# A change to a kernel

A Trainium2 kernel in Tile for eight cores. Each change is traced through the code before it is run; then its result is given, and at the end why.

## The inputs

From the reference program:

~~~python
kernel_name = 'mk_macaron_d1_jaxref_r8_0dc3fc'
~~~

The reference program's inputs, by name, type and shape, before any split over the cores:

~~~text
L0_attn_hidden_states: bfloat16 [16, 256, 128]
L0_attn_Wq: bfloat16 [128, 128]
L0_attn_Wk: bfloat16 [128, 128]
L0_attn_Wv: bfloat16 [128, 128]
L0_attn_Wo: bfloat16 [128, 128]
L0_ffn_gate_w: bfloat16 [8, 128]
L0_ffn_expert_bias: bfloat16 [8]
L0_ffn_w1: bfloat16 [8, 128, 352]
L0_ffn_w2: bfloat16 [8, 352, 128]
L0_ffn_w3: bfloat16 [8, 128, 352]
~~~

## The kernel

This version passes the check below.

~~~python
import numpy as np
import ml_dtypes
import concourse.tile as tile
import concourse.bass as bass
from concourse import mybir
from concourse.masks import make_identity
BF = mybir.dt.bfloat16
F32 = mybir.dt.float32
ACTF = mybir.ActivationFunctionType
ALU = mybir.AluOpType
AX = mybir.AxisListType
NE, D, HID = 8, 128, 352
KC = (128, 128, 96)
EPS = 1e-5
def input_shard_spec():
    return {"L0_attn_hidden_states": (("core_a", "core_b", "hbm"), None, None)}
def hid_cols(w, k):
    return w[:, k:256:2] if k < 2 else w[:, 256:352]
def kernel(tc, ins, outs):
    nc = tc.nc
    x_d = ins["L0_attn_hidden_states"]
    out = outs[0]
    V, S, G, T = nc.vector, nc.scalar, nc.gpsimd, nc.tensor
    mask_np = np.zeros((128, 4), np.float32)
    for p in range(128):
        mask_np[p, (p % 32) // 8] = 1.0
    mask_d = nc.inline_tensor(mask_np, name="headmask")
    with tc.sbuf_pool(name="const", bufs=1) as cp, tc.sbuf_pool(name="work", bufs=1) as wp, \
            tc.psum_pool(name="misc", bufs=1) as mp:
        xb = cp.tile([128, 4, D], BF, name="xb")
        nc.sync.dma_start(out=xb[:].rearrange("p (b c) d -> p b c d", b=2),
                          in_=x_d.rearrange("b (p c) d -> p b c d", c=2))
        gate = cp.tile([8, D], BF, name="gate")
        nc.scalar.dma_start(out=gate[:], in_=ins["L0_ffn_gate_w"][:, :])
        bias = cp.tile([128, NE], BF, name="bias")
        nc.scalar.dma_start(out=bias[:], in_=ins["L0_ffn_expert_bias"].rearrange("(o e) -> o e", o=1).to_broadcast([128, NE]))
        w1 = cp.tile([128, NE, HID], BF, name="w1")
        w3 = cp.tile([128, NE, HID], BF, name="w3")
        w2 = cp.tile([128, NE, 3, D], BF, name="w2")
        for lo, hi in ((0, 1), (1, 2), (2, 4), (4, 6), (6, 8)):
            for t, nm in ((w1, "L0_ffn_w1"), (w3, "L0_ffn_w3")):
                nc.sync.dma_start(out=t[:, lo:hi, :], in_=ins[nm][lo:hi, :, :].rearrange("e d h -> d e h"))
            nc.sync.dma_start(out=w2[:, lo:hi, 0:2, :],
                              in_=ins["L0_ffn_w2"][lo:hi, 0:256, :].rearrange("e (p k) d -> p e k d", k=2))
            nc.sync.dma_start(out=w2[0:96, lo:hi, 2, :],
                              in_=ins["L0_ffn_w2"][lo:hi, 256:352, :].rearrange("e p d -> p e d"))
        wqkvo = cp.tile([128, 4, D], BF, name="wqkvo")
        for i, nm in enumerate(("Wq", "Wk", "Wv", "Wo")):
            nc.sync.dma_start(out=wqkvo[:, i, :], in_=ins["L0_attn_" + nm][:, :])
        hmask = cp.tile([128, 4], F32, name="hmask")
        nc.scalar.dma_start(out=hmask[:], in_=mask_d[:, :])
        ident = cp.tile([128, 128], BF, name="ident")
        make_identity(nc, ident[:])
        vaug = cp.tile([128, 4, 16, 9], BF, name="vaug")
        G.memset(vaug[:, :, :, 8:9], 1.0)
        epst = cp.tile([128, 1], F32, name="epst")
        G.memset(epst[:], EPS)
        gT = cp.tile([128, NE], BF, name="gT")
        ps = mp.tile([128, 512], BF, name="ps", tag="m")
        T.transpose(ps[:, 0:8], gate[:], ident[0:8, 0:8])
        V.tensor_copy(gT[:], ps[:, 0:8])
        wT = cp.tile([128, 4, D], BF, name="wT")
        def ln_stats(x, tag):
            st = wp.tile([128, 4, 6], F32, name="st", tag=tag + "st")
            mv = wp.tile([128, 4, 2], F32, name="mv", tag=tag + "mv")
            for c in range(4):
                V.bn_stats(st[:, c, :], x[:, c, :])
                V.bn_aggr(mv[:, c, :], st[:, c, :])
            rstd = wp.tile([128, 4], F32, name="rstd", tag=tag + "rstd")
            S.activation(rstd[:], mv[:, :, 1], ACTF.Ln, bias=epst[:])
            S.activation(rstd[:], rstd[:], ACTF.Exp, scale=-0.5)
            return mv, rstd
        def ffn(x, tag):
            mv, rstd = ln_stats(x, tag)
            hi = wp.tile([128, 4, D], BF, name="hi", tag="hi")
            lo = wp.tile([128, 4, D], BF, name="lo", tag="lo")
            for c in range(4):
                V.tensor_scalar(hi[:, c, :], x[:, c, :], mv[:, c, 0:1], None, op0=ALU.subtract)
                V.scalar_tensor_tensor(lo[:, c, :], x[:, c, :], mv[:, c, 0:1], hi[:, c, :],
                                       op0=ALU.subtract, op1=ALU.subtract)
            hiT = wp.tile([128, 512], BF, name="hiT", tag="hiT")
            loT = wp.tile([128, 512], BF, name="loT", tag="loT")
            for src, dst in ((hi, hiT), (lo, loT)):
                pt = fp.tile([128, 512], BF, name="pt", tag="s")
                for c in range(4):
                    T.transpose(pt[:, c * 128:(c + 1) * 128], src[:, c, :], ident[:])
                S.copy(dst[:], pt[:])
            lg = fp.tile([128, 4, NE], F32, name="lg", tag="s")
            for c in range(4):
                T.matmul(lg[:, c, :], lhsT=hiT[:, c * 128:(c + 1) * 128], rhs=gT[:], start=True, stop=False)
                T.matmul(lg[:, c, :], lhsT=loT[:, c * 128:(c + 1) * 128], rhs=gT[:], start=False, stop=True)
            rb = rstd[:].unsqueeze(2).to_broadcast([128, 4, NE])
            z = wp.tile([128, 4, NE], F32, name="z", tag="z")
            V.tensor_tensor(z[:], lg[:], rb, op=ALU.mult)
            m = wp.tile([128, 4], F32, name="m", tag="m")
            V.tensor_reduce(m[:], z[:], axis=AX.X, op=ALU.max)
            V.tensor_tensor(z[:], z[:], m[:].unsqueeze(2).to_broadcast([128, 4, NE]), op=ALU.subtract)
            S.activation(z[:], z[:], ACTF.Exp)
            sm = wp.tile([128, 4], F32, name="sm", tag="sm")
            V.tensor_reduce(sm[:], z[:], axis=AX.X, op=ALU.add)
            V.reciprocal(sm[:], sm[:])
            V.tensor_tensor(z[:], z[:], sm[:].unsqueeze(2).to_broadcast([128, 4, NE]), op=ALU.mult)
            sel = wp.tile([128, 4, NE], F32, name="sel", tag="sel")
            V.tensor_tensor(sel[:], z[:], bias[:].unsqueeze(1).to_broadcast([128, 4, NE]), op=ALU.add)
            top = wp.tile([128, 4, 8], F32, name="top", tag="top")
            for c in range(4):
                V.max(top[:, c, :], sel[:, c, :])
            V.tensor_tensor(sel[:], sel[:], top[:, :, 1:2].to_broadcast([128, 4, NE]), op=ALU.is_ge)
            V.tensor_tensor(z[:], z[:], rb, op=ALU.mult)
            wgt = wp.tile([128, 4, NE], BF, name="wgt", tag="wgt")
            V.tensor_tensor(wgt[:], z[:], sel[:], op=ALU.mult)
            y = fp.tile([128, 4, D], F32, name="y", tag="y", bufs=1)
            for e in range(NE):
                sb = fp.tile([128, 512], F32, name="sb", tag="s")
                for c in range(4):
                    T.matmul(sb[:, c * 128:(c + 1) * 128],
                             lhsT=wgt[:, c, e:e + 1].to_broadcast([128, 128]), rhs=ident[:],
                             start=True, stop=True)
                xs = wp.tile([128, 512], BF, name="xs", tag="xs", bufs=3)
                V.tensor_tensor(xs[:], hiT[:], sb[:], op=ALU.mult)
                hs = []
                for k in range(3):
                    a = fp.tile([128, 512], F32, name="a", tag="ab", bufs=4)
                    b = fp.tile([128, 512], F32, name="b", tag="ab", bufs=4)
                    M = KC[k]
                    T.matmul(a[0:M, :], lhsT=hid_cols(w1[:, e, :], k), rhs=xs[:], start=True, stop=True)
                    T.matmul(b[0:M, :], lhsT=hid_cols(w3[:, e, :], k), rhs=xs[:], start=True, stop=True)
                    sl = wp.tile([128, 512], BF, name="sl", tag="sl", bufs=4)
                    S.activation(sl[0:M, :], a[0:M, :], ACTF.Silu)
                    h = wp.tile([128, 512], BF, name="h", tag="h", bufs=6)
                    V.tensor_tensor(h[0:M, :], sl[0:M, :], b[0:M, :], op=ALU.mult)
                    hs.append(h)
                for k in range(3):
                    M = KC[k]
                    for c in range(4):
                        T.matmul(y[:, c, :], lhsT=hs[k][0:M, c * 128:(c + 1) * 128], rhs=w2[0:M, e, k, :],
                                 start=(e == 0 and k == 0 and c == 0), stop=(e == NE - 1 and k == 2),
                                 skip_group_check=True)
            return y
        x1 = wp.tile([128, 4, D], F32, name="x1")
        with tc.psum_pool(name="ffn1", bufs=2, reuse_waits="tile") as fp:
            y = ffn(xb, "f1")
            for c in range(4):
                V.scalar_tensor_tensor(x1[:, c, :], y[:, c, :], 0.5, xb[:, c, :], op0=ALU.mult, op1=ALU.add)
        ps = mp.tile([128, 512], BF, name="ps", tag="m")
        for i in range(4):
            T.transpose(ps[:, i * 128:(i + 1) * 128], wqkvo[:, i, :], ident[:])
        V.tensor_copy(wT[:], ps[:])
        x2 = wp.tile([128, 4, D], F32, name="x2")
        with tc.psum_pool(name="attn", bufs=3, reuse_waits="tile") as ap_:
            mv, rstd = ln_stats(x1, "at")
            xh = wp.tile([128, 4, D], BF, name="xh")
            xhT = wp.tile([128, 512], BF, name="xhT")
            pt = ap_.tile([128, 512], BF, name="pt", tag="o", bufs=1)
            for c in range(4):
                V.tensor_scalar(xh[:, c, :], x1[:, c, :], mv[:, c, 0:1], rstd[:, c:c + 1],
                                op0=ALU.subtract, op1=ALU.mult)
                T.transpose(pt[:, c * 128:(c + 1) * 128], xh[:, c, :], ident[:])
            S.copy(xhT[:], pt[:])
            kT = wp.tile([128, 512], BF, name="kT")
            qm = wp.tile([128, 4, 512], BF, name="qm")
            pk = ap_.tile([128, 1024], F32, name="pk", tag="S")
            T.matmul(pk[:, 0:512], lhsT=wT[:, 1, :], rhs=xhT[:], start=True, stop=True)
            T.matmul(pk[:, 512:1024], lhsT=wT[:, 0, :], rhs=xhT[:], start=True, stop=True)
            S.copy(kT[:], pk[:, 0:512])
            for j in range(4):
                V.tensor_scalar(qm[:, j, :], pk[:, 512:1024], hmask[:, j:j + 1], None, op0=ALU.mult)
            pv = ap_.tile([128, 4, D], F32, name="pv", tag="S")
            for c in range(4):
                T.matmul(pv[:, c, :], lhsT=xhT[:, c * 128:(c + 1) * 128], rhs=wT[:, 2, :], start=True, stop=True)
            S.copy(vaug[:, :, :, 0:8], pv[:].rearrange("p c (h d) -> p c h d", d=8))
            for b in range(2):
                o = ap_.tile([128, 2, 16, 9], F32, name="o", tag="o", bufs=1)
                first = True
                for jp in range(2):
                    for gp in range(2):
                        pts = []
                        for tci in range(2):
                            sp = ap_.tile([128, 2, 512], F32, name="sp", tag="S")
                            for gi in range(2):
                                g = gp * 2 + gi
                                r = slice(32 * g, 32 * g + 32)
                                T.matmul(sp[:, gi, :], lhsT=kT[r, b * 256 + tci * 128: b * 256 + tci * 128 + 128],
                                         rhs=qm[r, 2 * jp:2 * jp + 2, b * 256:(b + 1) * 256], start=True, stop=True)
                            pe = wp.tile([128, 2, 2, 256], BF, name="pe", tag="pe", bufs=6)
                            S.activation(pe[:].rearrange("p a b c -> p a (b c)"), sp[:], ACTF.Exp, scale=float(1 / np.sqrt(8)))
                            pts.append(pe)
                        for gi in range(2):
                            for jj in range(2):
                                h = 4 * (gp * 2 + gi) + 2 * jp + jj
                                for sc in range(2):
                                    for tci in range(2):
                                        T.matmul(o[:, sc, h, :], lhsT=pts[tci][:, gi, jj, sc * 128:(sc + 1) * 128],
                                                 rhs=vaug[:, 2 * b + tci, h, :], start=first, stop=tci == 1,
                                                 skip_group_check=True)
                                        first = False
                rl = wp.tile([128, 2, 16, 1], F32, name="rl", tag="rl", bufs=2)
                V.reciprocal(rl[:], o[:, :, :, 8:9])
                ao = wp.tile([128, 2, 16, 8], BF, name="ao", tag="ao", bufs=2)
                V.tensor_tensor(ao[:].rearrange("p a h d -> p (a h) d"), o[:].rearrange("p a h d -> p (a h) d")[:, :, 0:8],
                                rl[:].rearrange("p a h d -> p (a h) d").to_broadcast([128, 32, 8]), op=ALU.mult)
                pt = mp.tile([128, 256], BF, name="pt2", tag="m")
                for sc in range(2):
                    T.transpose(pt[:, sc * 128:(sc + 1) * 128], ao[:, sc, :, :].rearrange("p h d -> p (h d)"), ident[:])
                aoT = wp.tile([128, 256], BF, name="aoT", tag="aoT", bufs=2)
                V.tensor_copy(aoT[:], pt[:])
                py = mp.tile([128, 2, D], F32, name="py", tag="m")
                for sc in range(2):
                    T.matmul(py[:, sc, :], lhsT=aoT[:, sc * 128:(sc + 1) * 128], rhs=wT[:, 3, :], start=True, stop=True)
                V.tensor_tensor(x2[:, 2 * b:2 * b + 2, :], py[:], x1[:, 2 * b:2 * b + 2, :], op=ALU.add)
        mine = wp.tile([128, 4, D], BF, name="mine")
        with tc.psum_pool(name="ffn2", bufs=2, reuse_waits="tile") as fp:
            y = ffn(x2, "f2")
            V.scalar_tensor_tensor(mine[:], y[:], 0.5, x2[:], op0=ALU.mult, op1=ALU.add)
        every = wp.tile([128, 8, 512], BF, name="every")
        with tc.collective(replica_groups=[list(range(8))], shared_outs=[every[:]], sems=1) as cc:
            (recv,) = cc.sems
            cc.remote_dma_broadcast_einops(every[:], mine[:].rearrange("p c d -> p (c d)"), remote_sem=recv, repeat="R p f -> S p R f")
            cc.wait_inc(recv, 16, acquire=[every[:]])
        ov = out.rearrange("(r b) (p c) d -> r p b c d", b=2, c=2)
        ev = every[:].rearrange("p r (b c d) -> p r b c d", b=2, c=2)
        for r in range(8):
            nc.sync.dma_start(out=ov[r], in_=ev[:, r])
~~~

## The check

Each version is built for the chip and then run in the instruction-level simulator with its race detector on. The run must end, and the outputs must be finite and agree with the reference within bounds. A version can fail by a data race, a semaphore race, a deadlock, NaN or inf, wrong values, a read of memory that it has not written, or a refusal by the build. The simulator fills memory that was never written with NaN and refuses most reads of bytes that still belong to an earlier tile. Tile gives a tile its slot at its first write; tiles of one tag take their slots in the order in which the code first writes them, while other ready work may be reordered; a deadlock over slots is found when the kernel is built.

## Change 1, to the kernel above

~~~diff
--- before.py
+++ after.py
@@ -1,223 +1,424 @@
 import numpy as np
-import ml_dtypes
 import concourse.tile as tile
 import concourse.bass as bass
 from concourse import mybir
 from concourse.masks import make_identity
 BF = mybir.dt.bfloat16
 F32 = mybir.dt.float32
+I32 = mybir.dt.int32
 ACTF = mybir.ActivationFunctionType
 ALU = mybir.AluOpType
 AX = mybir.AxisListType
+ET = mybir.EngineType
 NE, D, HID = 8, 128, 352
 KC = (128, 128, 96)
 EPS = 1e-5
+LNEXP = "natural_log_exp_and_others"
 def input_shard_spec():
     return {"L0_attn_hidden_states": (("core_a", "core_b", "hbm"), None, None)}
-def hid_cols(w, k):
-    return w[:, k:256:2] if k < 2 else w[:, 256:352]
+def constants():
+    t = np.zeros((128, 30), np.float32)
+    for p in range(128):
+        t[p, (p % 32) // 8] = 1.0
+        t[p, 4:12] = np.arange(8) - 100
+        t[p, 12:20] = 8.0 ** np.arange(8)
+        t[p, 20] = p if p < 8 else 0
+        for e in range(8):
+            t[p, 21 + e] = 1.0 if p < e else (-100.0 if p == e else 0.0)
+        t[p, 29] = 1.0
+    return t
+def drive(main, side, every=1):
+    for _ in main:
+        for _ in range(every):
+            next(side, None)
+    for _ in side:
+        pass
 def kernel(tc, ins, outs):
     nc = tc.nc
     x_d = ins["L0_attn_hidden_states"]
     out = outs[0]
     V, S, G, T = nc.vector, nc.scalar, nc.gpsimd, nc.tensor
-    mask_np = np.zeros((128, 4), np.float32)
-    for p in range(128):
-        mask_np[p, (p % 32) // 8] = 1.0
-    mask_d = nc.inline_tensor(mask_np, name="headmask")
+    tab_d = nc.inline_tensor(constants(), name="ctab")
     with tc.sbuf_pool(name="const", bufs=1) as cp, tc.sbuf_pool(name="work", bufs=1) as wp, \
-            tc.psum_pool(name="misc", bufs=1) as mp:
+            tc.psum_pool(name="ps", bufs=1, reuse_waits="tile") as pp_, \
+            tc.manual_schedule(engines={ET.PE, ET.DVE, ET.Activation}):
+        nbufs = {"S": 3, "a": 2, "m": 1, "o": 1, "y": 1}
+        turn = [0]
+        def bank(shape, dt, tags):
+            turn[0] += 1
+            tag = tags[turn[0] % len(tags)]
+            return pp_.tile(shape, dt, name="ps_" + tag, tag=tag, bufs=nbufs[tag])
+        S.preload_act_table_set(LNEXP)
         xb = cp.tile([128, 4, D], BF, name="xb")
         nc.sync.dma_start(out=xb[:].rearrange("p (b c) d -> p b c d", b=2),
                           in_=x_d.rearrange("b (p c) d -> p b c d", c=2))
         gate = cp.tile([8, D], BF, name="gate")
         nc.scalar.dma_start(out=gate[:], in_=ins["L0_ffn_gate_w"][:, :])
+        tab = cp.tile([128, 30], F32, name="tab")
+        nc.scalar.dma_start(out=tab[:], in_=tab_d[:, :])
         bias = cp.tile([128, NE], BF, name="bias")
         nc.scalar.dma_start(out=bias[:], in_=ins["L0_ffn_expert_bias"].rearrange("(o e) -> o e", o=1).to_broadcast([128, NE]))
         w1 = cp.tile([128, NE, HID], BF, name="w1")
         w3 = cp.tile([128, NE, HID], BF, name="w3")
         w2 = cp.tile([128, NE, 3, D], BF, name="w2")
-        for lo, hi in ((0, 1), (1, 2), (2, 4), (4, 6), (6, 8)):
+        for lo, hi_ in ((0, 4), (4, 8)):
             for t, nm in ((w1, "L0_ffn_w1"), (w3, "L0_ffn_w3")):
-                nc.sync.dma_start(out=t[:, lo:hi, :], in_=ins[nm][lo:hi, :, :].rearrange("e d h -> d e h"))
-            nc.sync.dma_start(out=w2[:, lo:hi, 0:2, :],
-                              in_=ins["L0_ffn_w2"][lo:hi, 0:256, :].rearrange("e (p k) d -> p e k d", k=2))
-            nc.sync.dma_start(out=w2[0:96, lo:hi, 2, :],
-                              in_=ins["L0_ffn_w2"][lo:hi, 256:352, :].rearrange("e p d -> p e d"))
+                nc.sync.dma_start(out=t[:, lo:hi_, :], in_=ins[nm][lo:hi_, :, :].rearrange("e d h -> d e h"))
+            nc.sync.dma_start(out=w2[:, lo:hi_, 0:2, :],
+                              in_=ins["L0_ffn_w2"][lo:hi_, 0:256, :].rearrange("e (p k) d -> p e k d", k=2))
+            nc.sync.dma_start(out=w2[0:96, lo:hi_, 2, :],
+                              in_=ins["L0_ffn_w2"][lo:hi_, 256:352, :].rearrange("e p d -> p e d"))
         wqkvo = cp.tile([128, 4, D], BF, name="wqkvo")
         for i, nm in enumerate(("Wq", "Wk", "Wv", "Wo")):
             nc.sync.dma_start(out=wqkvo[:, i, :], in_=ins["L0_attn_" + nm][:, :])
-        hmask = cp.tile([128, 4], F32, name="hmask")
-        nc.scalar.dma_start(out=hmask[:], in_=mask_d[:, :])
         ident = cp.tile([128, 128], BF, name="ident")
         make_identity(nc, ident[:])
-        vaug = cp.tile([128, 4, 16, 9], BF, name="vaug")
-        G.memset(vaug[:, :, :, 8:9], 1.0)
         epst = cp.tile([128, 1], F32, name="epst")
         G.memset(epst[:], EPS)
-        gT = cp.tile([128, NE], BF, name="gT")
-        ps = mp.tile([128, 512], BF, name="ps", tag="m")
-        T.transpose(ps[:, 0:8], gate[:], ident[0:8, 0:8])
-        V.tensor_copy(gT[:], ps[:, 0:8])
+        cb = cp.tile([128, 30], BF, name="cb")
+        G.tensor_copy(cb[:], tab[:])
+        hmask = tab[:, 0:4]
+        iota = tab[:, 4:12]
+        pow8 = tab[:, 12:20]
+        ecol = cb[:, 20:21]
+        tri = cb[:, 21:29]
+        ones = cb[:, 29:30]
+        Pm, us, w8, sT = [], [], [], []
+        for b in range(2):
+            for lst, n, nm in ((Pm, 8, "Pm"), (us, 1, "us"), (w8, 1, "w8"), (sT, 256, "sT")):
+                t = cp.tile([128, n], BF, name="%s%d" % (nm, b))
+                G.memset(t[:], 0.0)
+                lst.append(t)
+        vaug = [cp.tile([128, 2, 16, 9], BF, name="vaug%d" % b) for b in range(2)]
+        for b in range(2):
+            G.memset(vaug[b][:, :, :, 8:9], 1.0)
+        gT = cp.tile([128, 2, NE], BF, name="gT")
         wT = cp.tile([128, 4, D], BF, name="wT")
-        def ln_stats(x, tag):
-            st = wp.tile([128, 4, 6], F32, name="st", tag=tag + "st")
-            mv = wp.tile([128, 4, 2], F32, name="mv", tag=tag + "mv")
-            for c in range(4):
+        hiT = [wp.tile([128, 256], BF, name="hiT%d" % b) for b in range(2)]
+        xs2 = [wp.tile([128, 256], BF, name="xs%d" % i) for i in range(2)]
+        hb = [wp.tile([128, 256], BF, name="hb%d" % k) for k in range(3)]
+        x1 = [wp.tile([128, 2, D], F32, name="x1_%d" % b) for b in range(2)]
+        x2 = [wp.tile([128, 2, D], F32, name="x2_%d" % b) for b in range(2)]
+        kT = [wp.tile([128, 256], BF, name="kT%d" % b) for b in range(2)]
+        qm = [wp.tile([128, 4, 256], BF, name="qm%d" % b) for b in range(2)]
+        mine = [wp.tile([128, 2, D], BF, name="mine%d" % b) for b in range(2)]
+        ofin = [None, None]
+        def copy(eng):
+            return S.copy if eng is S else eng.tensor_copy
+        def rsqrt(var, n, tag):
+            v = wp.tile([128, n], F32, name="nv", tag=tag + "nv")
+            y = wp.tile([128, n], F32, name="ny", tag=tag + "ny")
+            t = wp.tile([128, n], F32, name="nt", tag=tag + "nt")
+            G.tensor_scalar(v[:], var, EPS, None, op0=ALU.add)
+            G.tensor_scalar(y[:].bitcast(I32), v[:].bitcast(I32), -0.5, 1597463007.0, op0=ALU.mult, op1=ALU.add)
+            for _ in range(3):
+                G.tensor_tensor(t[:], y[:], y[:], op=ALU.mult)
+                G.tensor_tensor(t[:], t[:], v[:], op=ALU.mult)
+                G.tensor_scalar(t[:], t[:], -0.5, 1.5, op0=ALU.mult, op1=ALU.add)
+                G.tensor_tensor(y[:], y[:], t[:], op=ALU.mult)
+            return y
+        def ln_stats(x, n, tag):
+            st = wp.tile([128, n, 6], F32, name="st", tag=tag + "st")
+            mv = wp.tile([128, n, 2], F32, name="mv", tag=tag + "mv")
+            for c in range(n):
                 V.bn_stats(st[:, c, :], x[:, c, :])
+            for c in range(n):
                 V.bn_aggr(mv[:, c, :], st[:, c, :])
-            rstd = wp.tile([128, 4], F32, name="rstd", tag=tag + "rstd")
-            S.activation(rstd[:], mv[:, :, 1], ACTF.Ln, bias=epst[:])
-            S.activation(rstd[:], rstd[:], ACTF.Exp, scale=-0.5)
-            return mv, rstd
-        def ffn(x, tag):
-            mv, rstd = ln_stats(x, tag)
-            hi = wp.tile([128, 4, D], BF, name="hi", tag="hi")
-            lo = wp.tile([128, 4, D], BF, name="lo", tag="lo")
-            for c in range(4):
+            return mv
+        def gate_prep(tags):
+            gs = cp.tile([8, 1], F32, name="gs")
+            V.tensor_reduce(gs[:], gate[:], axis=AX.X, op=ALU.add)
+            V.tensor_scalar(gs[:], gs[:], 1.0 / D, None, op0=ALU.mult)
+            gh = cp.tile([8, 2, D], BF, name="gh")
+            V.tensor_scalar(gh[:, 0, :], gate[:], gs[:], None, op0=ALU.subtract)
+            V.scalar_tensor_tensor(gh[:, 1, :], gate[:], gs[:], gh[:, 0, :], op0=ALU.subtract, op1=ALU.subtract)
+            pg = bank([128, 2, NE], BF, tags)
+            for i in range(2):
+                T.transpose(pg[:, i, :], gh[:, i, :], ident[0:8, 0:8])
+            V.tensor_copy(gT[:], pg[:])
+        def router(x, bs, exact, key, tags, ev, res):
+            n = 2 * len(bs)
+            c_ = range(n)
+            def bc(t):
+                return t.unsqueeze(2).to_broadcast([128, n, NE])
+            def transposes(srcs, dst):
+                pt = bank([128, len(srcs) * 128], BF, tags)
+                for i, s in enumerate(srcs):
+                    T.transpose(pt[:, i * 128:(i + 1) * 128], s, ident[:])
+                copy(ev)(dst, pt[:])
+            if exact:
+                xT = wp.tile([128, 512], BF, name="xT", tag=key + "xT")
+                transposes([x[:, c, :] for c in c_], xT[:])
+                gate_prep(tags)
+            else:
+                xh = wp.tile([128, n, D], BF, name="xh", tag=key + "xh")
+                xl = wp.tile([128, n, D], BF, name="xl", tag=key + "xl")
+                V.tensor_copy(xh[:], x[:])
+                V.tensor_tensor(xl[:], x[:], xh[:], op=ALU.subtract)
+                xT = wp.tile([128, 512], BF, name="xT", tag=key + "xT")
+                yield
+                transposes([xh[:, c, :] for c in c_] + [xl[:, c, :] for c in c_], xT[:])
+            mv = ln_stats(x, n, key)
+            if exact:
+                rstd = wp.tile([128, n], F32, name="rstd", tag=key + "rs")
+                S.activation(rstd[:], mv[:, :, 1], ACTF.Ln, bias=epst[:])
+                S.activation(rstd[:], rstd[:], ACTF.Exp, scale=-0.5)
+            else:
+                rstd = rsqrt(mv[:, :, 1], n, key)
+            hi = wp.tile([128, n, D], BF, name="hi", tag=key + "hi")
+            for c in c_:
                 V.tensor_scalar(hi[:, c, :], x[:, c, :], mv[:, c, 0:1], None, op0=ALU.subtract)
-                V.scalar_tensor_tensor(lo[:, c, :], x[:, c, :], mv[:, c, 0:1], hi[:, c, :],
-                                       op0=ALU.subtract, op1=ALU.subtract)
-            hiT = wp.tile([128, 512], BF, name="hiT", tag="hiT")
-            loT = wp.tile([128, 512], BF, name="loT", tag="loT")
-            for src, dst in ((hi, hiT), (lo, loT)):
-                pt = fp.tile([128, 512], BF, name="pt", tag="s")
-                for c in range(4):
-                    T.transpose(pt[:, c * 128:(c + 1) * 128], src[:, c, :], ident[:])
-                S.copy(dst[:], pt[:])
-            lg = fp.tile([128, 4, NE], F32, name="lg", tag="s")
-            for c in range(4):
-                T.matmul(lg[:, c, :], lhsT=hiT[:, c * 128:(c + 1) * 128], rhs=gT[:], start=True, stop=False)
-                T.matmul(lg[:, c, :], lhsT=loT[:, c * 128:(c + 1) * 128], rhs=gT[:], start=False, stop=True)
-            rb = rstd[:].unsqueeze(2).to_broadcast([128, 4, NE])
-            z = wp.tile([128, 4, NE], F32, name="z", tag="z")
-            V.tensor_tensor(z[:], lg[:], rb, op=ALU.mult)
-            m = wp.tile([128, 4], F32, name="m", tag="m")
-            V.tensor_reduce(m[:], z[:], axis=AX.X, op=ALU.max)
-            V.tensor_tensor(z[:], z[:], m[:].unsqueeze(2).to_broadcast([128, 4, NE]), op=ALU.subtract)
-            S.activation(z[:], z[:], ACTF.Exp)
-            sm = wp.tile([128, 4], F32, name="sm", tag="sm")
-            V.tensor_reduce(sm[:], z[:], axis=AX.X, op=ALU.add)
-            V.reciprocal(sm[:], sm[:])
-            V.tensor_tensor(z[:], z[:], sm[:].unsqueeze(2).to_broadcast([128, 4, NE]), op=ALU.mult)
-            sel = wp.tile([128, 4, NE], F32, name="sel", tag="sel")
-            V.tensor_tensor(sel[:], z[:], bias[:].unsqueeze(1).to_broadcast([128, 4, NE]), op=ALU.add)
-            top = wp.tile([128, 4, 8], F32, name="top", tag="top")
-            for c in range(4):
+            yield
+            lg = bank([128, n, NE], F32, tags)
+            terms = [(0, 0), (0, 1)] + ([] if exact else [(n, 0)])
+            for c in c_:
+                for i, (off, j) in enumerate(terms):
+                    T.matmul(lg[:, c, :], lhsT=xT[:, (c + off) * 128:(c + off + 1) * 128], rhs=gT[:, j, :],
+                             start=i == 0, stop=i == len(terms) - 1)
+            m = wp.tile([128, n], F32, name="m", tag=key + "m")
+            V.tensor_reduce(m[:], lg[:], axis=AX.X, op=ALU.max)
+            ez = wp.tile([128, n, NE], F32, name="ez", tag=key + "ez")
+            z = wp.tile([128, n, NE], F32, name="z", tag=key + "z")
+            V.tensor_tensor(z[:], lg[:], bc(m[:]), op=ALU.subtract)
+            V.tensor_tensor(z[:], z[:], bc(rstd[:]), op=ALU.mult)
+            yield
+            S.activation(ez[:], z[:], ACTF.Exp)
+            if key != "r0":
+                S.preload_act_table(ACTF.Silu)
+            for j, b in enumerate(bs):
+                transposes([hi[:, 2 * j + c, :] for c in range(2)], hiT[b][:])
+            sm = wp.tile([128, n], F32, name="sm", tag=key + "sm")
+            V.tensor_reduce(sm[:], ez[:], axis=AX.X, op=ALU.add)
+            sel = wp.tile([128, n, NE], F32, name="sel", tag=key + "sel")
+            for c in c_:
+                V.scalar_tensor_tensor(sel[:, c, :], bias[:], sm[:, c:c + 1], ez[:, c, :], op0=ALU.mult, op1=ALU.add)
+            top = wp.tile([128, n, 8], F32, name="top", tag=key + "top")
+            for c in c_:
                 V.max(top[:, c, :], sel[:, c, :])
-            V.tensor_tensor(sel[:], sel[:], top[:, :, 1:2].to_broadcast([128, 4, NE]), op=ALU.is_ge)
-            V.tensor_tensor(z[:], z[:], rb, op=ALU.mult)
-            wgt = wp.tile([128, 4, NE], BF, name="wgt", tag="wgt")
-            V.tensor_tensor(wgt[:], z[:], sel[:], op=ALU.mult)
-            y = fp.tile([128, 4, D], F32, name="y", tag="y", bufs=1)
-            for e in range(NE):
-                sb = fp.tile([128, 512], F32, name="sb", tag="s")
-                for c in range(4):
-                    T.matmul(sb[:, c * 128:(c + 1) * 128],
-                             lhsT=wgt[:, c, e:e + 1].to_broadcast([128, 128]), rhs=ident[:],
-                             start=True, stop=True)
-                xs = wp.tile([128, 512], BF, name="xs", tag="xs", bufs=3)
-                V.tensor_tensor(xs[:], hiT[:], sb[:], op=ALU.mult)
-                hs = []
-                for k in range(3):
-                    a = fp.tile([128, 512], F32, name="a", tag="ab", bufs=4)
-                    b = fp.tile([128, 512], F32, name="b", tag="ab", bufs=4)
-                    M = KC[k]
-                    T.matmul(a[0:M, :], lhsT=hid_cols(w1[:, e, :], k), rhs=xs[:], start=True, stop=True)
-                    T.matmul(b[0:M, :], lhsT=hid_cols(w3[:, e, :], k), rhs=xs[:], start=True, stop=True)
-                    sl = wp.tile([128, 512], BF, name="sl", tag="sl", bufs=4)
-                    S.activation(sl[0:M, :], a[0:M, :], ACTF.Silu)
-                    h = wp.tile([128, 512], BF, name="h", tag="h", bufs=6)
-                    V.tensor_tensor(h[0:M, :], sl[0:M, :], b[0:M, :], op=ALU.mult)
-                    hs.append(h)
+            mk = wp.tile([128, n, NE], BF, name="mk", tag=key + "mk")
+            V.tensor_tensor(mk[:], sel[:], top[:, :, 1:2].to_broadcast([128, n, NE]), op=ALU.is_ge)
+            rr = wp.tile([128, n], F32, name="rr", tag=key + "rr")
+            V.reciprocal(rr[:], sm[:])
+            V.tensor_tensor(rr[:], rr[:], rstd[:], op=ALU.mult)
+            yield
+            pc = bank([8, 2], F32, tags)
+            for j in range(len(bs)):
+                for c in range(2):
+                    T.matmul(pc[:, j:j + 1], lhsT=mk[:, 2 * j + c, :], rhs=ones, start=c == 0, stop=c == 1)
+            for j, b in enumerate(bs):
+                V.tensor_scalar(us[b][0:8, :], pc[:, j:j + 1], 0.5, None, op0=ALU.is_gt)
+            wgt = wp.tile([128, n, NE], BF, name="wgt", tag=key + "wgt")
+            for c in c_:
+                V.scalar_tensor_tensor(wgt[:, c, :], ez[:, c, :], rr[:, c:c + 1], mk[:, c, :], op0=ALU.mult, op1=ALU.mult)
+            yield
+            px = bank([8, 2], F32, tags)
+            for j, b in enumerate(bs):
+                T.matmul(px[:, j:j + 1], lhsT=tri, rhs=us[b][:], start=True, stop=True)
+            ps = bank([8, n * 128], BF, tags)
+            for c in c_:
+                T.transpose(ps[:, c * 128:(c + 1) * 128], wgt[:, c, :], ident[:])
+            junk = wp.tile([8, 8], F32, name="junk", tag=key + "junk")
+            for j, b in enumerate(bs):
+                with nc.allow_low_precision(reason="powers of eight"):
+                    V.scalar_tensor_tensor(junk[:], iota[0:8, :], px[:, j:j + 1], pow8[0:8, :],
+                                           op0=ALU.is_equal, op1=ALU.mult, accum_out=w8[b][0:8, :])
+                V.tensor_scalar(Pm[b][0:8, :], iota[0:8, :], px[:, j:j + 1], None, op0=ALU.is_equal)
+            for j, b in enumerate(bs):
+                copy(ev)(sT[b][0:8, :], ps[:, j * 256:(j + 1) * 256])
+            yield
+            pl = bank([1, 4], F32, tags)
+            for j, b in enumerate(bs):
+                T.matmul(pl[:, 2 * j:2 * j + 1], lhsT=w8[b][:], rhs=ecol, start=True, stop=True)
+                T.matmul(pl[:, 2 * j + 1:2 * j + 2], lhsT=us[b][:], rhs=ones, start=True, stop=True)
+            li = wp.tile([1, 4], I32, name="li", tag=key + "li")
+            V.tensor_copy(li[:, 0:n], pl[:, 0:n])
+            for j, b in enumerate(bs):
+                res[b] = li[0:1, 2 * j:2 * j + 2]
+        why = "expert numbers and their count, made on chip from one-hot rows"
+        def scaled(b, i, tags):
+            sb = bank([128, 256], F32, tags)
+            T.matmul(sb[:], lhsT=Pm[b][:, i:i + 1].to_broadcast([128, 128]), rhs=sT[b][:], start=True, stop=True)
+            V.tensor_tensor(xs2[i % 2][:], hiT[b][:], sb[:], op=ALU.mult)
+        def ffn(b, li, tags, yout):
+            W = nc.values_load(li[:, 0:1], engines=[ET.PE], min_val=0, max_val=8 ** 8 - 1,
+                               skip_runtime_bounds_check_because=why)
+            nu = nc.values_load(li[:, 1:2], engines=[ET.PE, ET.DVE, ET.Activation], min_val=0, max_val=8,
+                                skip_runtime_bounds_check_because=why)
+            ids = [(W >> (3 * i)) & 7 for i in range(8)]
+            y = bank([128, 2, D], F32, ["y"])
+            yout.append(y)
+            def mm2(e, k, first):
+                M = KC[k]
+                for c in range(2):
+                    T.matmul(y[:, c, :], lhsT=hb[k][0:M, c * 128:(c + 1) * 128],
+                             rhs=w2[0:M, bass.ds(e, 1), k, :].rearrange("p o d -> p (o d)"),
+                             start=first and k == 0 and c == 0, stop=True, skip_group_check=True)
+            def block(i):
                 for k in range(3):
                     M = KC[k]
-                    for c in range(4):
-                        T.matmul(y[:, c, :], lhsT=hs[k][0:M, c * 128:(c + 1) * 128], rhs=w2[0:M, e, k, :],
-                                 start=(e == 0 and k == 0 and c == 0), stop=(e == NE - 1 and k == 2),
-                                 skip_group_check=True)
-            return y
-        x1 = wp.tile([128, 4, D], F32, name="x1")
-        with tc.psum_pool(name="ffn1", bufs=2, reuse_waits="tile") as fp:
-            y = ffn(xb, "f1")
-            for c in range(4):
-                V.scalar_tensor_tensor(x1[:, c, :], y[:, c, :], 0.5, xb[:, c, :], op0=ALU.mult, op1=ALU.add)
-        ps = mp.tile([128, 512], BF, name="ps", tag="m")
+                    ab = bank([128, 2, 256], F32, tags)
+                    for j, w in enumerate((w1, w3)):
+                        wk = w[:, bass.ds(ids[i], 1), k:256:2] if k < 2 else w[:, bass.ds(ids[i], 1), 256:352]
+                        T.matmul(ab[0:M, j, :], lhsT=wk.rearrange("p o d -> p (o d)"), rhs=xs2[i % 2][:], start=True, stop=True)
+                    if k == 0 and i < 7:
+                        scaled(b, i + 1, tags)
+                    if i > 0:
+                        mm2(ids[i - 1], k, i == 1)
+                    sl = wp.tile([128, 256], BF, name="sl", tag="sl", bufs=3)
+                    S.activation(sl[0:M, :], ab[0:M, 0, :], ACTF.Silu)
+                    V.tensor_tensor(hb[k][0:M, :], sl[0:M, :], ab[0:M, 1, :], op=ALU.mult)
+            yield
+            block(0)
+            yield
+            block(1)
+            yield
+            for i in range(2, NE):
+                with tc.If(nu > i):
+                    block(i)
+                yield
+            last = ((W << 3) >> (nu * 3)) & 7
+            for k in range(3):
+                mm2(last, k, False)
+        def prep(b, y, tags, ev):
+            V.scalar_tensor_tensor(x1[b][:], y[:], 0.5, xb[:, 2 * b:2 * b + 2, :], op0=ALU.mult, op1=ALU.add)
+            mv = ln_stats(x1[b], 2, "at%d" % b)
+            rstd = rsqrt(mv[:, :, 1], 2, "at%d" % b)
+            yield
+            xn = wp.tile([128, 2, D], BF, name="xn", tag="xn", bufs=2)
+            pt = bank([128, 256], BF, tags)
+            for c in range(2):
+                V.tensor_scalar(xn[:, c, :], x1[b][:, c, :], mv[:, c, 0:1], rstd[:, c:c + 1], op0=ALU.subtract, op1=ALU.mult)
+                T.transpose(pt[:, c * 128:(c + 1) * 128], xn[:, c, :], ident[:])
+            xnT = wp.tile([128, 256], BF, name="xnT", tag="xnT", bufs=2)
+            copy(ev)(xnT[:], pt[:])
+            yield
+            pq = bank([128, 512], F32, tags)
+            T.matmul(pq[:, 0:256], lhsT=wT[:, 0, :], rhs=xnT[:], start=True, stop=True)
+            T.matmul(pq[:, 256:512], lhsT=wT[:, 1, :], rhs=xnT[:], start=True, stop=True)
+            qT = wp.tile([128, 256], BF, name="qT", tag="qT", bufs=2)
+            V.tensor_copy(qT[:], pq[:, 0:256])
+            copy(ev)(kT[b][:], pq[:, 256:512])
+            for j in range(4):
+                V.tensor_scalar(qm[b][:, j, :], qT[:], hmask[:, j:j + 1], None, op0=ALU.mult)
+            yield
+            pv = bank([128, 2, D], F32, tags)
+            for c in range(2):
+                T.matmul(pv[:, c, :], lhsT=xnT[:, c * 128:(c + 1) * 128], rhs=wT[:, 2, :], start=True, stop=True)
+            V.tensor_copy(vaug[b][:, :, :, 0:8], pv[:].rearrange("p c (h d) -> p c h d", d=8))
+        def attn(b):
+            o = bank([128, 2, 16, 9], F32, ["o"])
+            ofin[b] = o
+            prev = None
+            def pv(st):
+                n, pts = st
+                for gi in range(2):
+                    for jj in range(2):
+                        h = 4 * (n % 2 * 2 + gi) + 2 * (n // 2) + jj
+                        for sc in range(2):
+                            for tci in range(2):
+                                T.matmul(o[:, sc, h, :], lhsT=pts[tci][gi][:, jj, sc * 128:(sc + 1) * 128],
+                                         rhs=vaug[b][:, tci, h, :], start=n == 0 and gi == 0 and jj == 0 and sc == 0 and tci == 0,
+                                         stop=tci == 1, skip_group_check=True)
+            for n in range(4):
+                jp, gp = n // 2, n % 2
+                pts = [[None] * 2, [None] * 2]
+                for tci in range(2):
+                    for gi in range(2):
+                        g = gp * 2 + gi
+                        r = slice(32 * g, 32 * g + 32)
+                        sp = bank([128, 2, 256], F32, ["S"])
+                        T.matmul(sp[:], lhsT=kT[b][r, tci * 128: tci * 128 + 128],
+                                 rhs=qm[b][r, 2 * jp:2 * jp + 2, :], start=True, stop=True)
+                        pe = wp.tile([128, 2, 256], BF, name="pe", tag="pe", bufs=12)
+                        S.activation(pe[:], sp[:], ACTF.Exp, scale=float(1 / np.sqrt(8)))
+                        pts[tci][gi] = pe
+                    if tci == 0:
+                        if prev is not None:
+                            pv(prev)
+                        yield
+                prev = (n, pts)
+                yield
+            pv(prev)
+        def tail(b, tags, ev):
+            o = ofin[b]
+            rl = wp.tile([128, 2, 16, 1], F32, name="rl", tag="rl", bufs=2)
+            V.reciprocal(rl[:], o[:, :, :, 8:9])
+            ao = wp.tile([128, 2, 16, 8], BF, name="ao", tag="ao", bufs=2)
+            V.tensor_tensor(ao[:].rearrange("p a h d -> p (a h) d"), o[:].rearrange("p a h d -> p (a h) d")[:, :, 0:8],
+                            rl[:].rearrange("p a h d -> p (a h) d").to_broadcast([128, 32, 8]), op=ALU.mult)
+            yield
+            pt = bank([128, 256], BF, tags)
+            for sc in range(2):
+                T.transpose(pt[:, sc * 128:(sc + 1) * 128], ao[:, sc, :, :].rearrange("p h d -> p (h d)"), ident[:])
+            aoT = wp.tile([128, 256], BF, name="aoT", tag="aoT", bufs=2)
+            copy(ev)(aoT[:], pt[:])
+            yield
+            py = bank([128, 2, D], F32, tags)
+            for sc in range(2):
+                T.matmul(py[:, sc, :], lhsT=aoT[:, sc * 128:(sc + 1) * 128], rhs=wT[:, 3, :], start=True, stop=True)
+            V.tensor_tensor(x2[b][:], py[:], x1[b][:], op=ALU.add)
+        def chain(*gens):
+            for g in gens:
+                yield from g
+        wide = ["S", "S", "S", "a", "a"]
+        r1 = {}
+        for _ in router(xb, [0, 1], True, "r1", ["m", "o", "S"], S, r1):
+            pass
+        ys = []
+        pw = bank([128, 512], BF, ["o"])
+        f0 = ffn(0, r1[0], wide, ys)
+        next(f0)
+        scaled(0, 0, wide)
+        next(f0)
         for i in range(4):
-            T.transpose(ps[:, i * 128:(i + 1) * 128], wqkvo[:, i, :], ident[:])
-        V.tensor_copy(wT[:], ps[:])
-        x2 = wp.tile([128, 4, D], F32, name="x2")
-        with tc.psum_pool(name="attn", bufs=3, reuse_waits="tile") as ap_:
-            mv, rstd = ln_stats(x1, "at")
-            xh = wp.tile([128, 4, D], BF, name="xh")
-            xhT = wp.tile([128, 512], BF, name="xhT")
-            pt = ap_.tile([128, 512], BF, name="pt", tag="o", bufs=1)
-            for c in range(4):
-                V.tensor_scalar(xh[:, c, :], x1[:, c, :], mv[:, c, 0:1], rstd[:, c:c + 1],
-                                op0=ALU.subtract, op1=ALU.mult)
-                T.transpose(pt[:, c * 128:(c + 1) * 128], xh[:, c, :], ident[:])
-            S.copy(xhT[:], pt[:])
-            kT = wp.tile([128, 512], BF, name="kT")
-            qm = wp.tile([128, 4, 512], BF, name="qm")
-            pk = ap_.tile([128, 1024], F32, name="pk", tag="S")
-            T.matmul(pk[:, 0:512], lhsT=wT[:, 1, :], rhs=xhT[:], start=True, stop=True)
-            T.matmul(pk[:, 512:1024], lhsT=wT[:, 0, :], rhs=xhT[:], start=True, stop=True)
-            S.copy(kT[:], pk[:, 0:512])
-            for j in range(4):
-                V.tensor_scalar(qm[:, j, :], pk[:, 512:1024], hmask[:, j:j + 1], None, op0=ALU.mult)
-            pv = ap_.tile([128, 4, D], F32, name="pv", tag="S")
-            for c in range(4):
-                T.matmul(pv[:, c, :], lhsT=xhT[:, c * 128:(c + 1) * 128], rhs=wT[:, 2, :], start=True, stop=True)
-            S.copy(vaug[:, :, :, 0:8], pv[:].rearrange("p c (h d) -> p c h d", d=8))
-            for b in range(2):
-                o = ap_.tile([128, 2, 16, 9], F32, name="o", tag="o", bufs=1)
-                first = True
-                for jp in range(2):
-                    for gp in range(2):
-                        pts = []
-                        for tci in range(2):
-                            sp = ap_.tile([128, 2, 512], F32, name="sp", tag="S")
-                            for gi in range(2):
-                                g = gp * 2 + gi
-                                r = slice(32 * g, 32 * g + 32)
-                                T.matmul(sp[:, gi, :], lhsT=kT[r, b * 256 + tci * 128: b * 256 + tci * 128 + 128],
-                                         rhs=qm[r, 2 * jp:2 * jp + 2, b * 256:(b + 1) * 256], start=True, stop=True)
-                            pe = wp.tile([128, 2, 2, 256], BF, name="pe", tag="pe", bufs=6)
-                            S.activation(pe[:].rearrange("p a b c -> p a (b c)"), sp[:], ACTF.Exp, scale=float(1 / np.sqrt(8)))
-                            pts.append(pe)
-                        for gi in range(2):
-                            for jj in range(2):
-                                h = 4 * (gp * 2 + gi) + 2 * jp + jj
-                                for sc in range(2):
-                                    for tci in range(2):
-                                        T.matmul(o[:, sc, h, :], lhsT=pts[tci][:, gi, jj, sc * 128:(sc + 1) * 128],
-                                                 rhs=vaug[:, 2 * b + tci, h, :], start=first, stop=tci == 1,
-                                                 skip_group_check=True)
-                                        first = False
-                rl = wp.tile([128, 2, 16, 1], F32, name="rl", tag="rl", bufs=2)
-                V.reciprocal(rl[:], o[:, :, :, 8:9])
-                ao = wp.tile([128, 2, 16, 8], BF, name="ao", tag="ao", bufs=2)
-                V.tensor_tensor(ao[:].rearrange("p a h d -> p (a h) d"), o[:].rearrange("p a h d -> p (a h) d")[:, :, 0:8],
-                                rl[:].rearrange("p a h d -> p (a h) d").to_broadcast([128, 32, 8]), op=ALU.mult)
-                pt = mp.tile([128, 256], BF, name="pt2", tag="m")
-                for sc in range(2):
-                    T.transpose(pt[:, sc * 128:(sc + 1) * 128], ao[:, sc, :, :].rearrange("p h d -> p (h d)"), ident[:])
-                aoT = wp.tile([128, 256], BF, name="aoT", tag="aoT", bufs=2)
-                V.tensor_copy(aoT[:], pt[:])
-                py = mp.tile([128, 2, D], F32, name="py", tag="m")
-                for sc in range(2):
-                    T.matmul(py[:, sc, :], lhsT=aoT[:, sc * 128:(sc + 1) * 128], rhs=wT[:, 3, :], start=True, stop=True)
-                V.tensor_tensor(x2[:, 2 * b:2 * b + 2, :], py[:], x1[:, 2 * b:2 * b + 2, :], op=ALU.add)
-        mine = wp.tile([128, 4, D], BF, name="mine")
-        with tc.psum_pool(name="ffn2", bufs=2, reuse_waits="tile") as fp:
-            y = ffn(x2, "f2")
-            V.scalar_tensor_tensor(mine[:], y[:], 0.5, x2[:], op0=ALU.mult, op1=ALU.add)
-        every = wp.tile([128, 8, 512], BF, name="every")
-        with tc.collective(replica_groups=[list(range(8))], shared_outs=[every[:]], sems=1) as cc:
-            (recv,) = cc.sems
-            cc.remote_dma_broadcast_einops(every[:], mine[:].rearrange("p c d -> p (c d)"), remote_sem=recv, repeat="R p f -> S p R f")
-            cc.wait_inc(recv, 16, acquire=[every[:]])
-        ov = out.rearrange("(r b) (p c) d -> r p b c d", b=2, c=2)
-        ev = every[:].rearrange("p r (b c d) -> p r b c d", b=2, c=2)
-        for r in range(8):
-            nc.sync.dma_start(out=ov[r], in_=ev[:, r])
+            T.transpose(pw[:, i * 128:(i + 1) * 128], wqkvo[:, i, :], ident[:])
+        S.copy(wT[:], pw[:])
+        for _ in range(7):
+            next(f0)
+        f1 = ffn(1, r1[1], wide, ys)
+        next(f1, None)
+        next(f0, None)
+        scaled(1, 0, wide)
+        next(f1)
+        p0 = prep(0, ys[0], ["m", "o"], S)
+        next(p0)
+        drive(f1, p0)
+        S.preload_act_table_set(LNEXP)
+        drive(attn(0), prep(1, ys[1], ["m", "a", "a"], V))
+        r2 = {}
+        drive(attn(1), chain(tail(0, ["m", "a", "a"], V), router(x2[0], [0], False, "r0", ["m", "a", "a"], V, r2)))
+        S.preload_act_table(ACTF.Silu)
+        ys = []
+        f0 = ffn(0, r2[0], wide, ys)
+        next(f0)
+        scaled(0, 0, wide)
+        t1 = tail(1, ["m", "o"], V)
+        next(t1)
+        next(t1)
+        q1 = router(x2[1], [1], False, "r2", ["m", "o"], V, r2)
+        side = chain(t1, q1)
+        side_left = 4
+        for _ in f0:
+            if side_left:
+                next(side, None)
+                side_left -= 1
+        S.preload_act_table_set(LNEXP)
+        V.scalar_tensor_tensor(mine[0][:], ys[0][:], 0.5, x2[0][:], op0=ALU.mult, op1=ALU.add)
+        for _ in side:
+            pass
+        f1 = ffn(1, r2[1], wide, ys)
+        next(f1)
+        scaled(1, 0, wide)
+        for _ in f1:
+            pass
+        V.scalar_tensor_tensor(mine[1][:], ys[1][:], 0.5, x2[1][:], op0=ALU.mult, op1=ALU.add)
+        ov = out.rearrange("(r b) (p c) d -> b r p c d", b=2, c=2)
+        for b in range(2):
+            every = wp.tile([128, 8, 256], BF, name="every%d" % b)
+            with tc.collective(replica_groups=[list(range(8))], shared_outs=[every[:]], sems=1) as cc:
+                (recv,) = cc.sems
+                cc.remote_dma_broadcast_einops(every[:], mine[b][:].rearrange("p c d -> p (c d)"), remote_sem=recv, repeat="R p f -> S p R f")
+                cc.wait_inc(recv, 16, acquire=[every[:]])
+            ev_ = every[:].rearrange("p r (c d) -> p r c d", c=2)
+            for r in range(8):
+                nc.sync.dma_start(out=ov[b, r], in_=ev_[:, r])
~~~

### Trace

1. The diff in order.
- Constants: `mask_d` becomes `ctab` [128,30], with `cb` as its bf16 copy.
- PSUM: one pool with tags S3, a2, m1, o1, y1. PE, DVE and Activation are under `manual_schedule`.
- Weights arrive in two chunks. `Pm`, `us`, `w8`, `sT`, `vaug`, `hiT`, `xs2`, `hb`, `x1`, `x2`, `kT`, `qm` and `mine` become tiles per half or per index.
- `rsqrt` on GpSimd replaces Ln/Exp, except in the first router.
- The router uses a centred gate and builds a list of used experts.
- `ffn` visits only used experts, with register indices and `tc.If`.
- `prep`, `attn`, `tail` are generators interleaved by `drive`.
- Two collectives of [128,8,256] replace one.

2. PSUM space. 3+2+1+1+1 = 8 slots. The largest tiles are `[128,512]` bf16 (1024 B), `[128,512]` F32 (2048 B) and `o`, 288·4 = 1152 B. Each fits one 2 KiB bank, so all 8 banks are used exactly. GpSimd touches `mv`, `v`, `y`, `t`, `tab`, `cb` and memsets among others, all in SBUF.

3. Are the gate logits the same? `gh[:,0]+gh[:,1]` is gate minus its row mean, and x·(g−mean g) = (x−mean x)·g. For `xb` (bf16) the terms are (0,0),(0,1). For x2 they are xh·g0, xh·g1, xl·g0, with `xT` holding blocks 0..1 = xh and 2..3 = xl; offset n=2 is right. Each c's chain ends before the next `start`, so clearing the bank's bits harms no open group. `sel = bias*sm + ez` is the old score times sm>0, so the top two agree. `wgt = ez*(rstd/sm)*mk` is the old weight.

4. Does the expert list come out right? Take used experts 1, 4, 6. `tri[p,e]` is 1 for p<e and −100 at p=e. px[1] = −100, px[4] = 1−100 = −99, px[6] = −98; an unused 5 gives 2. `iota` is −100..−93, so ranks 0,1,2 match and 5 matches nothing. Thus `w8` = 1, 8, 64, and 0 elsewhere, if the accumulator output sums. The Trainium skill does not say which reduction this instruction's accumulator uses; the row sum is what the line needs. The bf16 accumulator sits under `allow_low_precision`, and powers of eight are exact in bf16. W = 1+32+384 = 417, whose octal digits from the low end are 1, 4, 6. At most W < 2^24, exact in fp32. Rows 8..127 of `us`, `w8`, `Pm`, `sT` are zeroed by `G.memset(t[:], 0.0)`, so K=128 matmuls read no unwritten bytes.

5. Trips of `ffn`. The top two guarantee nu≥2, so blocks 0 and 1 without an If are valid. Block 0 writes hb from xs2[0] and fills xs2[1]. Block 1 reads xs2[1], fills xs2[0], and does mm2 of ids[0] with `start` only at k=0, c=0. y[:,1,:] then finds clear bits and overwrites, as the Trainium skill's PSUM page describes. Block 4, if nu>4, uses xs2[0] and mm2 of ids[3]. At k each block after block 0 issues mm2 reading `hb[k]` before rewriting it. Block 7 skips `scaled`. After it, `last` = digit nu−1: with nu=3, (417·8)>>9 = 6. When an If is skipped, hb still holds block nu−1. Correct on each count.

6. Could the `y` slot, one buffer, cycle? f0 is advanced once, once, seven times (blocks 1..7), then `next(f0, None)` does the last mm2. f1's block(0) touches no y. `next(p0)` reads ys[0] into x1[0]; only then does `drive(f1, p0)` reach block(1), whose first mm2 writes the new y. prep(1) reads ys[1] before the second phase, and `mine[0]` reads ys[0] before the last f1. Closed.

7. Is slot `o` safe? `pw` is first written after router r1's uses and is read by `S.copy(wT[:], pw[:])` before p0 takes o. attn(0)'s o is read by tail(0) in its first step. In `drive`, attn(1) step 1 issues scores only, tail(0) step 1 reads, and attn(1) first writes its o at n=1, step 3. tail(1) reads o in its first `next`, before its own `pt` may take it. Closed by that interleaving.

8. `px` and `ps` are live together in the router. They are consecutive `bank` calls, so with ["m","o"] they take different tags. With ["m","a","a"] they take m/a or the two a slots, and attn(1) uses only S and o meanwhile. With ["m","o","S"] they differ. In `block`, ab and sb coexist in S/a; a slot's earlier readers always precede the new write in program order. No slot cycle found.

9. Attention rows. Score matmuls at different row groups g could run together. Each `sp` is now its own bank, so two row tiles do not share one while in flight; the PSUM page's warning about row tiles in one bank is met. The pe tag has 12 slots, four per n, and at most two n are live.

10. `rsqrt`: the integer bits of v pass through fp32, rounding the seed by at most about 128 units of the integer, far under the seed's 3% error. Three Newton steps take 3% to about 2e-3, 5e-6, then rounding. v is positive by EPS. No NaN appears.

11. Activation tables. Side step 1 finishes t1 and reaches q1's first yield; step 4 runs router r2's Exp between f0's Ifs, and the key is not "r0", so Silu is preloaded after it. The last f1 then starts Silu after a LNEXP preload. The ScalarE page says a missing function gives wrong results, but that a compiler pass puts a load before every activation needing one. So this costs time, not values; block(0), which is unconditional, comes first.

12. Register operands: `bass.ds(ids[i],1)` is bounded by &7. `W` is used by PE only, and `nu` is on the three engines named, which are the ones inside the If. Whether the builder accepts a shift by `nu*3` and manual scheduling around If is not in the printed lines.

13. Output: `mine[b]` holds token 2p+c of batch b, `ov[b, r]` is [p,c,d], and `every` is a separate tile per b with its own collective semaphore. Each wait of 16 has the same form for the same eight senders, with `acquire=[every[:]]` before the output DMAs. w2 rows 96..127 of k=2 are never written, and `w2[0:M, ...]` with M=96 never reads them.

14. Weighing. No value error, slot cycle or unordered access was found. The riskiest new access is the register-indexed weight read with the list behind it; step 4's ranks and `last` in step 5 close it. Residual risk lies in unprinted builder checks and the accumulator's reduction. The forecast is a pass.

Verdict before the run: it passes the check (chance of passing: 75 in 100).

### Result

The version passed the check.

## Why change 1 passed

A near version deadlocked:

~~~text
concourse.bass_interp.DeadlockException: Deadlock detected!
Tile ps_y_528 (needed by I-565, InstMatmult from kernel.py::253) is waiting for a slot of tag 'y' of pool 'ps' (bufs=1); all of that tag's slots are held by ps_y_298.
If the tiles on a line above must be live at the same time, raise bufs= for their tag or give some of them another tag.
Core 0, ins I-566, InstMatmult from kernel.py::253 deadlocked waiting for instruction I-565, InstMatmult from kernel.py::253 to start in instruction I-566
Core 0, ins I-569, InstTensorTensor from kernel.py::269 deadlocked waiting for instruction I-565, InstMatmult from kernel.py::253 to complete in instruction I-569
[cut]
~~~

From that version to this one:

~~~diff
--- before.py
+++ after.py
@@ -382,4 +382,5 @@
         next(f1)
         p0 = prep(0, ys[0], ["m", "o"], S)
+        next(p0)
         drive(f1, p0)
         S.preload_act_table_set(LNEXP)
~~~

The change could most easily have broken at tag "y", which has one buffer (`"y": 1`). `ys[0]`, the first FFN result, is read by the first line of `prep`: `V.scalar_tensor_tensor(x1[b][:], y[:], 0.5, ...)`. The second `ffn` first writes its own y tile in `block(1)`, because `block(0)` skips `mm2` (`if i > 0`).

`drive(f1, p0)` advances f1 before p0. Without the extra `next(p0)`, block(1) is written ahead of that read.

`tc.manual_schedule(engines={ET.PE, ET.DVE, ET.Activation})` covers PE and DVE, and the message fits both keeping written order. I-565, a matmul, needs ps_y_528 while ps_y_298 holds the slot. I-569, an InstTensorTensor (likely the `hb[k]` multiply, which must follow the `mm2` that reads `hb[k]`), waits for I-565. The releasing x1 read would sit later on DVE, so the cycle closes.

The added `next(p0)` runs that read after block(0) and before block(1). The slot's last reader then precedes the new tile's first write, and the wait can end.

The rule, from the message and the code: with one buffer and kept order, the old tile's last read must not stand, on its engine, behind an instruction that waits for the new tile's first write; here, with both outside `tc.If`, writing it before that first write is enough.

The trace in hindsight. The forecast was right. Step 6 decided it: it found that "f1's block(0) touches no y" and that `next(p0)` reads `ys[0]` before `drive(f1, p0)` reaches block(1); the near version's message confirms that dependence. Recounted, f0's advances of one, one and seven, then the last `mm2`, are correct. 

Step 4 left the accumulator's reduction open and said that the line needs the row sum. That was too narrow: each row has at most one nonzero product, so a row maximum would give the same value, and the pass does not tell the two apart. Step 12 left the shift by `nu*3` and manual scheduling around `tc.If` to unprinted builder rules; the pass shows the builder accepts both here. Step 11's table loads rest on the ScalarE page's compiler pass; the simulator result does not settle that on the chip.

To carry over. When generators are interleaved under a manual engine order and share a one-buffer PSUM tag, find the old tile's last read and check that it is written before the step that first writes the next tile, noting which generator the driver advances first.
